# A change to a kernel

A Trainium2 kernel in Tile. Each change is traced through the code before it is run; then its result is given, and at the end why.

## The inputs

From the reference program:

~~~python
kernel_name = 'mk_hybrid_d1_jaxref_r4_695f6b'
~~~

The reference program's inputs, by name, type and shape:

~~~text
L0_attn_a_x: float32 [8, 512, 256]
L0_attn_a_Wp1: float32 [256, 256]
L0_attn_a_bp1: float32 [256]
L0_attn_a_Wp2: float32 [256, 256]
L0_attn_a_bp2: float32 [256]
L0_attn_a_conv_w: float32 [256, 256]
L0_attn_a_conv_b: float32 [256]
L0_attn_a_Wa: float32 [256, 256]
L0_attn_a_ba: float32 [256]
L0_attn_a_Wx: float32 [256, 256]
L0_attn_a_bx: float32 [256]
L0_attn_a_Lam: float32 [256]
L0_attn_a_Wp3: float32 [256, 256]
L0_attn_a_bp3: float32 [256]
L0_attn_b_x_re: float32 [512]
L0_attn_b_x_im: float32 [512]
L0_attn_b_nu_log: float32 [512]
L0_attn_b_theta_log: float32 [512]
L0_attn_b_gamma_log: float32 [512]
L0_attn_b_B_re: float32 [512, 256]
L0_attn_b_B_im: float32 [512, 256]
L0_attn_b_C_re: float32 [256, 512]
L0_attn_b_C_im: float32 [256, 512]
L0_attn_b_D: float32 [256, 256]
L0_ffn_qweights: int32 [6, 256, 256]
L0_ffn_scales: float32 [6, 256, 16]
L0_ffn_biases: float32 [6, 256]
L0_ffn_lora_a: float32 [6, 32, 256]
L0_ffn_lora_b: float32 [6, 256, 32]
L0_ffn_ln_gamma: float32 [3, 256]
L0_ffn_ln_beta: float32 [3, 256]
~~~

## The kernel

This version passes the check below.

~~~python
import heapq
from contextlib import ExitStack
import numpy as np
import concourse.bass as bass
import concourse.tile as tile
from concourse import mybir
from concourse._compat import with_exitstack
from concourse.masks import make_identity
F32 = mybir.dt.float32
F32R = mybir.dt.float32r
I32 = mybir.dt.int32
AF = mybir.ActivationFunctionType
ALU = mybir.AluOpType
PSUM = bass.MemoryType.PSUM
P = 128
D = 256
NCH = 8
TOK = 512
EPS = 1e-5
RING = {"sm": 64, "hh": 4, "gh": 4, "z": 5, "t2": 27, "bst": 2, "bmv": 2, "bve": 2, "rq_i": 2, "rq_j": 2, "rq_t": 4, "rq_y": 4}
K = dict(GRP=4, AG=2, NY=4, NW=2, TA=15.0, TF=5.8, TB=4.2, DE=6.0, DG=7.0, DS=1.1, DM=10.0, OF=6.0, OB=0.0, O1=0.0, LOCK=0, SP=0.05, SA=0.1, SD=0.1, SG=0.1,
         n0=-14.0, n1=-6.0, hs=-4.0, gs=-3.0, a0=-8.0, a1=-2.0, a2=7.8, a3=10.4, a4=13.0, a5=15.0, a6=7.0, a7=10.0,
         e_cl="G", e_m="V", e_mh="V", e_ml="G", e_ch="V", e_s="G", e_sl="V", e_hl="G", e_hh="A", e_sq2="G", e_w="G", e_wh="A", V4N=0, V4F=0, e_xh="G", p0=6.0, p1=14.0, p2=90.0, p3=60.0)
for _k in K:
    globals()[_k] = K[_k]
VECS = ["bp1", "bp2", "conv_b", "ba", "bx", "Lam", "bp3",
        "b0", "b1", "b2", "b3", "b4", "b5", "g0", "g1", "g2", "e0", "e1", "e2",
        "x_re", "x_im", "theta", "nu", "gam"]
VW = [2] * 19 + [4] * 5
VOFF = dict(zip(VECS, np.cumsum([0] + VW[:-1]).tolist()))
VN = sum(VW)
INV_2PI = 0x28be60db9391054a7f09d5f47d4d377036d8a5664f10e4107f9458eaf7aef158
def turn_parts(e):
    f = (INV_2PI << e) % (1 << 256)
    return [float(((f >> (256 - 12 * (i + 1))) & 0xFFF) / 2.0 ** (12 * (i + 1))) for i in range(3)]
class Buf:
    def __init__(self, pool, tag, slots, shape, dtype, name):
        self.pool, self.tag, self.slots, self.shape, self.dtype, self.name = pool, tag, slots, tuple(shape), dtype, name
        self.parts = self.shape[1] if len(self.shape) == 3 else 1
        self.tile, self.last = None, [None] * self.parts
        self.readers = [[] for _ in range(self.parts)]
        self.first, self.users = None, 0
    def get(self):
        if self.tile is None:
            self.tile = self.pool.tile(list(self.shape), self.dtype, tag=self.tag, bufs=max(self.slots, 1), name=self.name)
        return self.tile
class View:
    def __init__(self, buf, steps=(), shape=None, parts=None, whole=True):
        self.buf, self.steps, self.whole = buf, steps, whole
        self.shape = buf.shape if shape is None else shape
        self.parts = range(buf.parts) if parts is None else parts
    def __getitem__(self, idx):
        shape = np.broadcast_to(np.int8(0), self.shape)[idx].shape
        parts = self.parts
        if self.whole and self.buf.parts > 1 and isinstance(idx, tuple) and len(idx) > 1:
            k = idx[1]
            parts = [k] if isinstance(k, int) else list(range(self.buf.parts))[k]
        return View(self.buf, self.steps + (lambda a: a[idx],), shape, parts, False)
    def bitcast(self, dt):
        return View(self.buf, self.steps + (lambda a: a.bitcast(dt),), self.shape, self.parts, self.whole)
    def as_shape(self, *free):
        names = "abc"[:len(self.shape) - 1]
        new = "xyz"[:len(free)]
        flat = "p " + " ".join(names) + " -> p (" + " ".join(names) + ")"
        split = "p (" + " ".join(new) + ") -> p " + " ".join(new)
        dims = dict(zip(new, free))
        return View(self.buf, self.steps + (lambda a: a.rearrange(flat).rearrange(split, **dims),),
                    (self.shape[0],) + free, self.parts, False)
    def ap(self):
        a = self.buf.get()
        for f in self.steps:
            a = f(a)
        return a
class Op:
    __slots__ = "port i eng method args kw dur table phase deps nblock succ allocs frees start end".split()
class Program:
    def __init__(self, nc, tc):
        self.nc, self.tc, self.ops = nc, tc, []
        self.engines = {"PE": nc.tensor, "ACT": nc.scalar, "DVE": nc.vector, "POOL": nc.gpsimd, "SP": nc.sync}
        self.phase, self.table = 0, None
        self.tags = {}
    def engine(self, name):
        program = self
        class Proxy:
            def __getattr__(self, method):
                return lambda *a, **k: program.add(name, method, a, k)
        return Proxy()
    def add(self, eng, method, args, kw):
        o = Op()
        o.i, o.eng, o.method, o.args, o.kw = len(self.ops), eng, method, args, kw
        o.dur = duration(eng, method, args, kw)
        o.table = TABLE.get(args[2]) if method == "activation" else None
        if o.table and o.table != self.table:
            self.table, self.phase = o.table, self.phase + 1
        o.phase = self.phase if o.table else None
        deps, o.allocs = set(), []
        o.succ, o.frees = [], []
        views = [v for v in list(args) + list(kw.values()) if isinstance(v, View)]
        for n, v in enumerate(views):
            write = v is args[0]
            b = v.buf
            if b.first is None:
                assert write, (method, b.name)
                b.first = o
                if b.slots:
                    o.allocs.append(b)
            elif b.slots:
                deps.add(b.first)
            for p in v.parts:
                if b.last[p] is not None:
                    deps.add(b.last[p])
                if write:
                    deps.update(b.readers[p])
        for v in views:
            for p in v.parts:
                if v is args[0]:
                    v.buf.last[p], v.buf.readers[p] = o, []
                else:
                    v.buf.readers[p].append(o)
        for b in {v.buf for v in views}:
            if b.slots:
                b.users += 1
                o.frees.append(b)
        deps.discard(o)
        o.deps = deps
        for d in deps:
            d.succ.append(o)
        o.nblock = len(deps)
        o.port = LOCK and (eng == "POOL" or (eng == "DVE" and not any(in_psum(v) for v in views) and
                                             (len(views) > 2 or method in ("tensor_copy", "tensor_scalar"))))
        self.ops.append(o)
    def schedule(self):
        free_at = {e: 0.0 for e in self.engines}
        slack = {"PE": SP, "ACT": SA, "DVE": SD, "POOL": SG, "SP": 0.0}
        port = 0.0
        slots, order = {}, {}
        for o in self.ops:
            for b in o.allocs:
                slots.setdefault(b.tag, [0.0] * b.slots)
                order.setdefault(b.tag, []).append(b)
        for q in order.values():
            q.reverse()
        left, ended = {}, {}
        phases = {}
        for o in self.ops:
            if o.phase is not None:
                phases[o.phase] = phases.get(o.phase, 0) + 1
        phase, table, dma, warm = 1, None, 0.0, 3.4
        ready = {e: [] for e in self.engines}
        for o in self.ops:
            if o.nblock == 0:
                ready[o.eng].append(o)
        done = []
        while len(done) < len(self.ops):
            best = None
            for e, q in ready.items():
                cand, lim = [], None
                for o in q:
                    if o.phase is not None and o.phase != phase:
                        continue
                    t = free_at[e]
                    if o.port:
                        t = max(t, port)
                    for d in o.deps:
                        t = max(t, d.end + LATENCY[d.eng, e])
                    if o.table and o.table != table:
                        t += SWITCH
                    ok = True
                    for b in o.allocs:
                        n = len(slots[b.tag])
                        if n == 0 or b not in order[b.tag][-n:]:
                            ok = False
                            break
                        t = max(t, min(slots[b.tag]))
                    if ok:
                        cand.append((t, o))
                if not cand:
                    continue
                lim = min(t for t, _ in cand) + slack[e]
                t, o = min(((t, o) for t, o in cand if t <= lim), key=lambda x: x[1].i)
                if best is None or (t, o.i) < (best[0], best[1].i):
                    best = (t, o)
            assert best is not None, "no instruction can go on"
            t, o = best
            ready[o.eng].remove(o)
            dur = o.dur
            if o.eng == "PE":
                if t - free_at["PE"] > 2.6:
                    warm = t + 3.4
                if t < warm:
                    dur *= 2
            o.start, o.end = t, t + dur
            if o.port:
                port = o.end
            if o.eng == "SP":
                free_at["SP"] = t + 0.48
                dma = max(dma, t + 1.1) + o.dur
                o.end = dma
            else:
                free_at[o.eng] = o.end
            if o.table:
                table = o.table
                phases[o.phase] -= 1
                while phases.get(phase) == 0:
                    phase += 1
            for b in o.allocs:
                order[b.tag].remove(b)
                q = slots[b.tag]
                q.remove(min(q))
                left[b] = b.users
            for b in o.frees:
                left[b] -= 1
                ended[b] = max(ended.get(b, 0.0), o.end)
                if left[b] == 0:
                    slots[b.tag].append(ended[b] + 0.2)
            for s in o.succ:
                s.nblock -= 1
                if s.nblock == 0:
                    ready[s.eng].append(s)
            done.append(o)
        self.time = max(o.end for o in done)
        return sorted(done, key=lambda o: o.start)
    def write(self):
        table = None
        done = self.schedule()
        with self.tc.manual_schedule():
            for o in done:
                if o.table and o.table != table:
                    table = o.table
                    self.nc.scalar.preload_act_table_set(table)
                args = [a.ap() if isinstance(a, View) else a for a in o.args]
                kw = {k: a.ap() if isinstance(a, View) else a for k, a in o.kw.items()}
                getattr(self.engines[o.eng], o.method)(*args, **kw)
TABLE = {AF.Gelu: "gelu_and_others", AF.Tanh: "gelu_and_others", AF.Exp: "natural_log_exp_and_others",
         AF.Ln: "natural_log_exp_and_others", AF.Sqrt: "sqrt_and_others", AF.Sin: "trig_and_small"}
SWITCH = 1.28
LATENCY = {(a, b): 0.2 for a in ("PE", "ACT", "DVE", "POOL", "SP") for b in ("PE", "ACT", "DVE", "POOL", "SP")}
LATENCY.update({("ACT", "ACT"): 0.153, ("ACT", "DVE"): 0.142, ("ACT", "PE"): 0.28, ("ACT", "POOL"): 0.17, ("DVE", "DVE"): 0.127,
                ("DVE", "PE"): 0.256, ("DVE", "POOL"): 0.155, ("PE", "PE"): 0.0, ("POOL", "ACT"): 0.08, ("POOL", "DVE"): 0.074,
                ("POOL", "POOL"): 0.097, ("SP", "PE"): 1.0, ("SP", "DVE"): 0.9, ("SP", "ACT"): 1.0, ("SP", "POOL"): 1.0})
def in_psum(v):
    return isinstance(v, View) and v.buf.tag in ("y", "w", "v")
def duration(eng, method, args, kw):
    out = args[0]
    n = int(np.prod(out.shape[1:]))
    if eng == "SP":
        return n * out.shape[0] * 4 / 3.6e5
    if eng == "PE":
        if method == "transpose":
            return 0.107
        r = args[1].buf.dtype
        return max(n * (4 if r is F32 else 1) / 2400.0, 0.11) + 0.003
    psum = any(in_psum(v) for v in list(args) + list(kw.values()))
    if eng == "ACT":
        ptrs = sum(isinstance(kw.get(k), View) for k in ("scale", "bias"))
        return 0.094 + n / 1200.0 - 0.04 * psum + 0.093 * ptrs
    if eng == "DVE":
        if method == "bn_stats":
            return 0.335
        if method == "tensor_reduce":
            return 0.602
        if method == "tensor_scalar" and any(isinstance(a, View) for a in args[2:]):
            return 0.12 + n / 1250.0
        if method == "scalar_tensor_tensor" and psum:
            return 0.13 + n / 960.0
        if method in ("tensor_copy", "tensor_scalar", "tensor_single_scalar") and not psum:
            return 0.067 + n / 1920.0
        return 0.067 + n / 960.0
    if method == "tensor_tensor":
        return 0.147 + n / 475.0
    return 0.17 + n / 1000.0
@with_exitstack
def hybrid_kernel(ctx: ExitStack, tc: tile.TileContext, x_tok, x_cm, w_a, c_t, q_t, sc, la, b_nat, bc_t, d_t, vecs, out):
    F0 = NCH * TA + OF
    B0 = F0 + 3 * NCH * TF + OB
    F1 = B0 + NCH * TB + O1
    nc = tc.nc
    prog = Program(nc, tc)
    V, G, A, T, S = E_ = [prog.engine(e) for e in ("DVE", "POOL", "ACT", "PE", "SP")]
    EN = dict(zip("VGATS", E_))
    const = ctx.enter_context(tc.tile_pool(name="const", bufs=1))
    ring = ctx.enter_context(tc.tile_pool(name="ring", bufs=1))
    psum = ctx.enter_context(tc.tile_pool(name="psum", bufs=1, space=PSUM))
    uid = [0]
    def nm(s):
        uid[0] += 1
        return f"{s}_{uid[0]}"
    def ctile(shape, dt, name):
        return View(Buf(const, name, 0, shape, dt, name))
    def rtile(tag, dt=F32, shape=(P, 2, TOK)):
        return View(Buf(ring, tag, RING[tag], shape, dt, nm(tag)))
    def half(dt=F32, shape=(P, TOK)):
        return rtile("t2", dt, shape)
    def stile(shape=(P, 2, D), dt=F32):
        return half(dt, shape)
    def lo_tiles():
        return [half(F32R), half(F32R)]
    def bank(tag, bufs):
        return View(Buf(psum, tag, bufs, (P, TOK), F32, nm(tag)))
    def ybank():
        return bank("y", NY)
    def wbank():
        return bank("w", NW)
    def vbank():
        return bank("v", 8 - NY - NW)
    def act(out_ap, in_ap, func, **kw):
        A.activation(out_ap, in_ap, func, **kw)
    vec = ctile([P, VN], F32, "vec")
    X = [ctile([P, 2, TOK], F32, f"X{c}") for c in range(NCH)]
    H = [ctile([P, 2, TOK], F32, f"H{c}") for c in range(NCH)]
    def col(name, j, n=1):
        return vec[:, VOFF[name] + j: VOFF[name] + j + n]
    def load_w(src, shape=(P, 2, D), dt=F32):
        t = stile(shape, dt)
        S.dma_start(t, src)
        return t
    def load_x(c):
        S.dma_start(X[c].as_shape(4, D), x_tok[c])
    WH, WL = {}, {}
    def split(dst_h, dst_l, src, eng_h=V, eng_l=G):
        if eng_h is A:
            A.activation(dst_h, src, AF.Copy)
        else:
            eng_h.tensor_copy(dst_h, src)
        if isinstance(dst_l, list):
            for k, d in enumerate(dst_l):
                eng_l.tensor_tensor(d, src[:, k, :], dst_h[:, k, :], ALU.subtract)
        else:
            eng_l.tensor_tensor(dst_l, src, dst_h, ALU.subtract)
    def wtiles(name):
        if name in "p1 p2c a x p3".split():
            WH[name], WL[name] = half(F32R, (P, 2, D)), half(F32R, (P, 2, D))
        else:
            WH[name], WL[name] = ctile([P, 2, D], F32R, f"wh_{name}"), ctile([P, 2, D], F32R, f"wl_{name}")
    def weight(name, src, eng_h=V, eng_l=G):
        wtiles(name)
        split(WH[name], WL[name], src, eng_h, eng_l)
    def weight_half(name, k, src):
        if name not in WH:
            wtiles(name)
        A.activation(WH[name][:, k, :], src, AF.Copy)
        V.tensor_tensor(WL[name][:, k, :], src, WH[name][:, k, :], ALU.subtract)
    ident = ctile([P, P], F32, "ident")
    make_identity(nc, ident.buf.get())
    ident.buf.first = ident
    ones_r = ctile([P, P], F32R, "ones_r")
    V.memset(ones_r.bitcast(F32), 1.0 / D)
    ones_f = ctile([P, P], F32, "ones_f")
    V.memset(ones_f, 1.0 / D)
    eps_t = ctile([P, 1], F32, "eps")
    V.memset(eps_t, EPS)
    CE = [1.9875691500E-4, 1.3981999507E-3, 8.3334519073E-3, 4.1665795894E-2, 1.6666665459E-1, 5.0000001201E-1]
    LOG2E, LN2A, LN2B = 1.44269504088896341, 0.693359375, -2.12194440e-4
    MAGIC = 12582912.0
    sm_n = [0]
    def sm(n, dt=F32):
        sm_n[0] += 1
        return View(Buf(ring, "sm", RING["sm"], (P, n), dt, nm("sm")))
    def sfloor(v, n, eng):
        r, g, o = sm(n), sm(n), sm(n)
        eng.tensor_scalar(r, v, MAGIC, -MAGIC, ALU.add, ALU.add)
        V.tensor_tensor(g, r, v, ALU.is_gt)
        eng.tensor_tensor(o, r, g, ALU.subtract)
        return o
    def pow2(k, n, eng):
        t = sm(n, I32)
        eng.tensor_scalar(t, k, 127.0, 8388608.0, ALU.add, ALU.mult)
        return t.bitcast(F32)
    def exp_cols(src, n, eng):
        x = sm(n)
        eng.tensor_scalar(x, src, -87.0, 88.0, ALU.max, ALU.min)
        v = sm(n)
        eng.tensor_scalar(v, x, LOG2E, 0.5, ALU.mult, ALU.add)
        k = sfloor(v, n, eng)
        r = sm(n)
        V.scalar_tensor_tensor(r, k, -LN2A, x, ALU.mult, ALU.add)
        r2 = sm(n)
        V.scalar_tensor_tensor(r2, k, -LN2B, r, ALU.mult, ALU.add)
        z = sm(n)
        eng.tensor_tensor(z, r2, r2, ALU.mult)
        y = sm(n)
        eng.tensor_scalar(y, r2, CE[0], CE[1], ALU.mult, ALU.add)
        for c in CE[2:]:
            t = sm(n)
            eng.tensor_tensor(t, y, r2, ALU.mult)
            y = sm(n)
            eng.tensor_scalar(y, t, c, 1.0, ALU.add, ALU.mult)
        t = sm(n)
        eng.tensor_tensor(t, y, z, ALU.mult)
        u = sm(n)
        eng.tensor_tensor(u, t, r2, ALU.add)
        p = pow2(k, n, eng)
        o = sm(n)
        V.scalar_tensor_tensor(o, u, 1.0, p, ALU.add, ALU.mult)
        return o
    def exp_cols_fma(src, n, eng):
        def fma(a, b, c):
            o = sm(n)
            for j in range(n):
                A.activation(o[:, j:j + 1], a[:, j:j + 1], AF.Identity,
                             scale=b[:, j:j + 1] if not isinstance(b, float) else b,
                             bias=c[:, j:j + 1])
            return o
        def cst(v):
            t = sm(n)
            eng.memset(t, v)
            return t
        x = sm(n)
        eng.tensor_scalar(x, src, -87.0, 88.0, ALU.max, ALU.min)
        v = fma(x, LOG2E, cst(0.5))
        k = sfloor(v, n, eng)
        r = fma(k, -LN2A, x)
        r = fma(k, -LN2B, r)
        z = sm(n)
        eng.tensor_tensor(z, r, r, ALU.mult)
        y = cst(CE[0])
        for c in CE[1:]:
            y = fma(y, r, cst(c))
        y = fma(y, z, r)
        p = pow2(k, n, eng)
        o = sm(n)
        V.scalar_tensor_tensor(o, y, 1.0, p, ALU.add, ALU.mult)
        return o
    def mm3(ps, name, xh, xl, mt):
        sl = slice(mt * P, (mt + 1) * P)
        wh, wl = WH[name], WL[name]
        seq = [(w, xh[:, k, :], k) for k in range(2) for w in (wh, wl)] + [(wh, xl[k], k) for k in range(2)]
        for n, (w, x, k) in enumerate(seq):
            T.matmul(ps, w[:, k, sl], x, start=n == 0, stop=n == len(seq) - 1)
    bc = ctile([P, 2], F32, "bc")
    kk = ctile([P, 2], F32, "kk")
    hba = ctile([P, 4], F32, "hba")
    def recurrent_prep():
        yield -30
        load_x(0)
        wp2 = load_w(w_a[1])
        cwt = load_w(c_t)
        S.dma_start(vec, vecs)
        wp1 = load_w(w_a[0])
        load_x(1)
        wa, wx = load_w(w_a[2]), load_w(w_a[3])
        yield -4
        for mt in range(2):
            ps = vbank()
            for h in range(2):
                T.matmul(ps[:, :D], wp2[:, h, mt * P:(mt + 1) * P], cwt[:, h, :], start=h == 0, stop=h == 1)
            weight_half("p2c", mt, ps[:, :D])
        for mt in range(2):
            ps = vbank()
            for h in range(2):
                T.matmul(ps[:, :1], cwt[:, h, mt * P:(mt + 1) * P], col("bp2", h), start=h == 0, stop=h == 1)
            V.tensor_tensor(bc[:, mt:mt + 1], ps[:, :1], col("conv_b", mt), ALU.add)
        yield 0.1
        weight("p1", wp1, A, V)
        yield 2.6
        V.tensor_scalar(hba, col("ba", 0, 4), 0.5, 1.0, ALU.mult, ALU.mult)
        weight("a", wa, A, G)
        yield 3.6
        weight("x", wx, A, G)
        yield 4
        w3 = load_w(w_a[4])
        for c in range(2, NCH):
            load_x(c)
        yield 12
        lamv = col("Lam", 0, 2)
        nl = sm(2)
        V.tensor_scalar(nl, lamv, -1.0, 1.0, ALU.mult, ALU.mult)
        na = sm(2)
        V.tensor_tensor(na, nl, lamv, ALU.min)
        ex = exp_cols(na, 2, V)
        den = sm(2)
        V.tensor_scalar(den, ex, 2.0, 1.0, ALU.add, ALU.mult)
        rden = sm(2)
        V.reciprocal(rden, den)
        sq_ = sm(2)
        V.tensor_tensor(sq_, ex, rden, ALU.mult)
        s2 = sm(2)
        V.tensor_tensor(s2, sq_, sq_, ALU.mult)
        acc = sm(2)
        V.memset(acc, 1.0 / 17)
        for d in (15, 13, 11, 9, 7, 5, 3, 1):
            t = sm(2)
            V.tensor_tensor(t, acc, s2, ALU.mult)
            acc = sm(2)
            V.tensor_scalar(acc, t, 1.0 / d, 1.0, ALU.add, ALU.mult)
        lp = sm(2)
        V.scalar_tensor_tensor(lp, acc, 2.0, sq_, ALU.mult, ALU.mult)
        sp = sm(2)
        V.scalar_tensor_tensor(sp, nl, 0.0, lp, ALU.max, ALU.add)
        V.tensor_scalar(kk, sp, -4.0, 1.0, ALU.mult, ALU.mult)
        yield 16
        V.tensor_scalar(w3, w3, 0.5, 1.0, ALU.mult, ALU.mult)
        weight("p3", w3, A, G)
    def rsqrt_cols(v, n, eng):
        sh, y0 = rtile("rq_i", I32, (P, n)), rtile("rq_j", I32, (P, n))
        eng.tensor_single_scalar(sh, v.bitcast(I32), 1, op=ALU.arith_shift_right)
        eng.tensor_scalar(y0, sh, -1.0, 1597463007.0, ALU.mult, ALU.add)
        y = y0.bitcast(F32)
        for i in range(3):
            t = rtile("rq_t", F32, (P, n))
            V.scalar_tensor_tensor(t, y, -0.5, y, ALU.mult, ALU.mult)
            u = rtile("rq_t", F32, (P, n))
            eng.tensor_tensor(u, t, v, ALU.mult)
            w = rtile("rq_y", F32, (P, n))
            V.scalar_tensor_tensor(w, u, 1.5, y, ALU.add, ALU.mult)
            y = w
        return y
    def pair_at(c, at):
        return (c // AG * AG + AG - 1) * TA + at + (c % AG) * 1.0
    def recurrent(c):
        t0 = c * TA
        yield t0 + a0
        t = X[c].as_shape(4, D)
        st = rtile("bst", F32, (P, 4, 6))
        mv = rtile("bmv", F32, (P, 4, 2))
        for s in range(4):
            V.bn_stats(st[:, s, :], t[:, s, :])
            V.bn_aggr(mv[:, s, :], st[:, s, :])
        ve = rtile("bve", F32, (P, 4))
        V.tensor_scalar(ve, mv[:, :, 1], EPS, 1.0, ALU.add, ALU.mult)
        rs = rsqrt_cols(ve, 4, V)
        for s in range(4):
            V.tensor_scalar(t[:, s, :], t[:, s, :], mv[:, s, 0:1], rs[:, s:s + 1], ALU.subtract, ALU.mult)
        yield t0 + a1
        xh, xl = rtile("hh", F32R), lo_tiles()
        for k in range(2):
            ps = vbank()
            for s in range(4):
                T.transpose(ps[:, s * P:(s + 1) * P], t[:, s, k * P:(k + 1) * P], ident)
            A.activation(xh[:, k, :], ps, AF.Copy)
            V.tensor_tensor(xl[k], ps, xh[:, k, :], ALU.subtract)
        S.dma_start(X[c], x_cm[c])
        yield t0
        xc = rtile("z")
        for mt in range(2):
            y = ybank()
            mm3(y, "p2c", xh, xl, mt)
            A.activation(xc[:, mt, :], y, AF.Relu, bias=bc[:, mt:mt + 1])
        ch, cl = rtile("gh", F32R), lo_tiles()
        split(ch, cl, xc, EN[e_ch], EN[e_cl])
        yield t0 + 2.6
        for mt in range(2):
            y = ybank()
            mm3(y, "p1", xh, xl, mt)
            act(H[c][:, mt, :], y, AF.Gelu, bias=col("bp1", mt))
        yield t0 + a2
        tr = rtile("hh")
        for mt in range(2):
            y = ybank()
            mm3(y, "a", ch, cl, mt)
            act(tr[:, mt, :], y, AF.Tanh, bias=hba[:, mt:mt + 1], scale=0.5)
        yield t0 + a3
        for mt in range(2):
            y = ybank()
            mm3(y, "x", ch, cl, mt)
            ti = half()
            act(ti, y, AF.Tanh, bias=hba[:, 2 + mt:3 + mt], scale=0.5)
            V.scalar_tensor_tensor(xc[:, mt, :], ti, 1.0, xc[:, mt, :], ALU.add, ALU.mult)
        yield pair_at(c, a4)
        for mt in range(2):
            act(tr[:, mt, :], tr[:, mt, :], AF.Exp, bias=kk[:, mt:mt + 1], scale=kk[:, mt:mt + 1])
        w = rtile("gh")
        G.tensor_tensor(w, tr, tr, ALU.mult)
        V.tensor_scalar(w, w, 1.0, 0.0, ALU.min, ALU.max)
        yield pair_at(c, a5)
        act(w, w, AF.Sqrt, scale=-1.0, bias=1.0)
        V.tensor_tensor(xc, xc, w, ALU.mult)
        for mt in range(2):
            V.tensor_tensor_scan(w[:, mt, :], tr[:, mt, :], xc[:, mt, :], 0.0, ALU.mult, ALU.add)
        yield pair_at(c, a5) + (c % AG) * TA + a6
        EN[e_m].tensor_tensor(xc, H[c], w, ALU.mult)
        mh, ml = rtile("gh", F32R), lo_tiles()
        split(mh, ml, xc, EN[e_mh], EN[e_ml])
        yield pair_at(c, a5) + (c % AG) * TA + a7
        for mt in range(2):
            y = wbank()
            mm3(y, "p3", mh, ml, mt)
            V.scalar_tensor_tensor(X[c][:, mt, :], y, col("bp3", mt), X[c][:, mt, :], ALU.add, ALU.add)
    cbias = ctile([P, 6], F32, "cbias")
    def ffn_weight(l):
        q = load_w(q_t[l], dt=I32)
        scb = load_w(sc[l])
        lab = load_w(la[l], (32, 2, D))
        lat, lbt = lab[:, 0, :], lab[:, 1, :]
        w = stile()
        V.tensor_scalar(w, q, -7.5, 1.0 / 7.5, ALU.add, ALU.mult)
        EN[e_w].tensor_tensor(w, w, scb, ALU.mult)
        for k in range(2):
            ps = vbank()
            T.matmul(ps[:, :D], lat[:, k * P:(k + 1) * P], lbt, start=True, stop=True)
            V.tensor_tensor(w[:, k, :], w[:, k, :], ps[:, :D], ALU.add)
        if l % 2 == 0:
            m = sm(2)
            V.tensor_reduce(m, w, axis=mybir.AxisListType.X, op=ALU.add)
            V.tensor_scalar(m, m, 1.0 / D, 1.0, ALU.mult, ALU.mult)
            for k in range(2):
                V.tensor_scalar(w[:, k, :], w[:, k, :], m[:, k:k + 1], 1.0, ALU.subtract, ALU.mult)
            ps = vbank()
            for k in range(2):
                T.matmul(ps[:, :1], ones_f, col(f"b{l}", k), start=k == 0, stop=k == 1)
            for k in range(2):
                V.tensor_tensor(cbias[:, l + k:l + k + 1], col(f"b{l}", k), ps[:, :1], ALU.subtract)
        weight(f"f{l}", w, EN[e_wh], G)
    def mean_of(s_tile):
        ps = vbank()
        T.matmul(ps, ones_f, s_tile, start=True, stop=True)
        return ps
    def var_of(sq, v4):
        s = half()
        EN[e_s].tensor_tensor(s, sq[0], sq[1], ALU.add)
        if v4:
            return [(ones_f, s)]
        sh, sl = half(F32R), half(F32R)
        split(sh, sl, s, V, EN[e_sl])
        return [(ones_r, sh), (ones_r, sl)]
    def rstd_of(parts):
        ps = vbank()
        for n, (w, x) in enumerate(parts):
            T.matmul(ps, w, x, start=n == 0, stop=n == len(parts) - 1)
        l = half()
        act(l, ps, AF.Ln, bias=eps_t)
        act(l, l, AF.Exp, scale=-0.5)
        return l
    def norm_front(c):
        s = half()
        EN[e_xh].tensor_tensor(s, X[c][:, 0, :], X[c][:, 1, :], ALU.add)
        ps = mean_of(s)
        for k in range(2):
            V.tensor_tensor(H[c][:, k, :], X[c][:, k, :], ps, ALU.subtract)
        sq = [half(), half()]
        for k in range(2):
            A.activation(sq[k], H[c][:, k, :], AF.Square)
        return var_of(sq, V4N)
    def norm_back(c, ps):
        r = rstd_of(ps)
        for k in range(2):
            V.tensor_tensor(H[c][:, k, :], H[c][:, k, :], r, ALU.mult)
    def h_split(c):
        hh, hl = rtile("hh", F32R), lo_tiles()
        split(hh, hl, H[c], EN[e_hh], EN[e_hl])
        return hh, hl
    def g_at(t0, n):
        k = n % GRP
        return t0 + (GRP - 1 - k) * TF + DG + k * DS
    def ffn(c, start, last):
        for blk in range(3):
            n = blk * NCH + c
            t0 = start + n * TF
            if blk == 0:
                yield t0 + n0
                ps = norm_front(c)
                yield t0 + n1
                norm_back(c, ps)
            yield t0 + hs
            hh, hl = h_split(c)
            yield t0
            sq = [half(), half()]
            ys = []
            for mt in range(2):
                y = ybank()
                mm3(y, f"f{2 * blk}", hh, hl, mt)
                A.activation(sq[mt], y, AF.Square, bias=cbias[:, 2 * blk + mt:2 * blk + mt + 1])
                ys.append(y)
            ps = var_of(sq, V4F)
            yield t0 + DE
            r = rstd_of(ps)
            z = rtile("z")
            for mt in range(2):
                V.scalar_tensor_tensor(z[:, mt, :], ys[mt], cbias[:, 2 * blk + mt:2 * blk + mt + 1], r, ALU.add, ALU.mult)
            yield g_at(t0, n)
            for mt in range(2):
                act(z[:, mt, :], z[:, mt, :], AF.Gelu, scale=col(f"g{blk}", mt), bias=col(f"e{blk}", mt))
            yield t0 + (GRP - 1) * TF + DM + gs
            gh, gl = rtile("gh", F32R), lo_tiles()
            split(gh, gl, z, V, V)
            dst = H[c]
            if blk == 2:
                G.tensor_tensor(X[c], H[c], X[c], ALU.add)
                dst = X[c]
            yield t0 + (GRP - 1) * TF + DM
            for mt in range(2):
                y = wbank()
                mm3(y, f"f{2 * blk + 1}", gh, gl, mt)
                V.scalar_tensor_tensor(dst[:, mt, :], y, col(f"b{2 * blk + 1}", mt), dst[:, mt, :], ALU.add, ALU.add)
        if last:
            S.dma_start(out[c], X[c])
    cb = ctile([P, 2], F32, "cb")
    def lru_prep():
        mod = exp_cols(exp_neg(exp_cols(col("nu", 0, 4), 4, G)), 4, G)
        gam = exp_cols(col("gam", 0, 4), 4, G)
        g2, g2n = sm(4), sm(4)
        G.tensor_scalar(g2, gam, 2.0, 1.0, ALU.mult, ALU.mult)
        G.tensor_scalar(g2n, gam, -2.0, 1.0, ALU.mult, ALU.mult)
        th = exp_cols_fma(col("theta", 0, 4), 4, G)
        r = th
        parts = []
        for e in range(120, -12, -12):
            d_, dm = sm(4), sm(4)
            G.tensor_scalar(dm, r, 2.0 ** -e, MAGIC, ALU.mult, ALU.add)
            G.tensor_scalar(d_, dm, -MAGIC, 1.0, ALU.add, ALU.mult)
            r2 = sm(4)
            V.scalar_tensor_tensor(r2, d_, -(2.0 ** e), r, ALU.mult, ALU.add)
            parts.append((e, d_))
            r = r2
        tot = sm(4)
        G.tensor_scalar(tot, r, 1.0 / (2.0 * np.pi), 1.0, ALU.mult, ALU.mult)
        def frac(v):
            t, o = sm(4), sm(4)
            G.tensor_scalar(t, v, MAGIC, -MAGIC, ALU.add, ALU.add)
            G.tensor_tensor(o, v, t, ALU.subtract)
            return o
        for e, d_ in parts:
            pa, pb, pc = turn_parts(e)
            for p_ in (pc, pb):
                t = sm(4)
                V.scalar_tensor_tensor(t, d_, p_, tot, ALU.mult, ALU.add)
                tot = t
            a_ = sm(4)
            G.tensor_scalar(a_, d_, pa, 1.0, ALU.mult, ALU.mult)
            t = sm(4)
            G.tensor_tensor(t, frac(a_), tot, ALU.add)
            tot = frac(t)
        yield F0 + p3
        sn, sh_ = sm(4), sm(4)
        act(sn, tot, AF.Sin, scale=2.0 * np.pi)
        act(sh_, tot, AF.Sin, scale=np.pi)
        cs = sm(4)
        V.scalar_tensor_tensor(cs, sh_, -2.0, sh_, ALU.mult, ALU.mult)
        lre, lim = sm(4), sm(4)
        V.scalar_tensor_tensor(lre, cs, 1.0, mod, ALU.add, ALU.mult)
        G.tensor_tensor(lim, sn, mod, ALU.mult)
        xr, xi = col("x_re", 0, 4), col("x_im", 0, 4)
        def mul(a, b):
            t = sm(4)
            G.tensor_tensor(t, a, b, ALU.mult)
            return t
        cre, cim = sm(4), sm(4)
        G.tensor_tensor(cre, mul(lre, xr), mul(lim, xi), ALU.subtract)
        G.tensor_tensor(cim, mul(lre, xi), mul(lim, xr), ALU.add)
        cre2, cim2 = sm(4), sm(4)
        G.tensor_scalar(cre2, cre, 2.0, 1.0, ALU.mult, ALU.mult)
        G.tensor_scalar(cim2, cim, -2.0, 1.0, ALU.mult, ALU.mult)
        dt_ = stile()
        S.dma_start(dt_, d_t)
        acc_c = [vbank(), vbank()]
        acc_m = [ybank(), ybank()]
        n = 0
        for i, cc, gg in ((0, cre2, g2), (1, cim2, g2n)):
            for j in range(2):
                bn, ct = load_w(b_nat[i][:, 2 * j:2 * j + 2]), load_w(bc_t[i][:, 2 * j:2 * j + 2])
                for h in range(2):
                    for jb in range(2):
                        T.matmul(acc_c[jb][:, :1], ct[:, h, jb * P:(jb + 1) * P], cc[:, 2 * j + h:2 * j + h + 1], start=n == 0, stop=n == 7)
                    G.tensor_scalar(ct[:, h, :], ct[:, h, :], gg[:, 2 * j + h:2 * j + h + 1], 1.0, ALU.mult, ALU.mult)
                    for ib in range(2):
                        T.matmul(acc_m[ib][:, :D], bn[:, h, ib * P:(ib + 1) * P], ct[:, h, :], start=n == 0, stop=n == 7)
                    n += 1
        for jb in range(2):
            V.tensor_copy(cb[:, jb:jb + 1], acc_c[jb][:, :1])
        for ib in range(2):
            V.tensor_tensor(dt_[:, ib, :], dt_[:, ib, :], acc_m[ib][:, :D], ALU.add)
        weight("m", dt_)
    def exp_neg(v):
        t = sm(4)
        G.tensor_scalar(t, v, -1.0, 1.0, ALU.mult, ALU.mult)
        return t
    def lru(c):
        t0 = B0 + c * TB
        yield t0 + n0
        ps = norm_front(c)
        yield t0 + n1
        norm_back(c, ps)
        yield t0 + hs
        hh, hl = h_split(c)
        yield t0
        for mt in range(2):
            y = wbank()
            mm3(y, "m", hh, hl, mt)
            V.scalar_tensor_tensor(X[c][:, mt, :], y, cb[:, mt:mt + 1], X[c][:, mt, :], ALU.add, ALU.add)
    def prep():
        for l in range(6):
            yield p0 + l * p1
            ffn_weight(l)
        yield p2
        yield from lru_prep()
    def chunk(c):
        yield from recurrent(c)
        yield from ffn(c, F0, False)
        yield from lru(c)
        yield from ffn(c, F1, True)
    def run(programs):
        heap = [(next(p), i) for i, p in enumerate(programs)]
        heapq.heapify(heap)
        while heap:
            t, i = heapq.heappop(heap)
            try:
                heapq.heappush(heap, (next(programs[i]), i))
            except StopIteration:
                pass
    run([recurrent_prep(), prep()] + [chunk(c) for c in range(NCH)])
    prog.write()
def kernel(**inputs):
    import concourse.bacc as bacc
    from concourse.bass_utils import run_bass_kernel_spmd
    a = {k: np.asarray(v) for k, v in inputs.items()}
    def get(block, name):
        return a[f"L0_{block}_{name}"]
    def rows(w):
        return w.reshape(-1, P, w.shape[-1]).transpose(1, 0, 2)
    def cols(v):
        return v.reshape(-1, P).T
    x = get("attn_a", "x")
    bias, gamma, beta = get("ffn", "biases"), get("ffn", "ln_gamma"), get("ffn", "ln_beta")
    parts = {n: get("attn_a", n) for n in ("bp1", "bp2", "conv_b", "ba", "bx", "Lam", "bp3")}
    parts.update({f"b{i}": bias[i] for i in range(6)})
    parts.update({f"g{i}": gamma[i] for i in range(3)})
    parts.update({f"e{i}": beta[i] for i in range(3)})
    parts.update({"x_re": get("attn_b", "x_re"), "x_im": get("attn_b", "x_im"), "theta": get("attn_b", "theta_log"),
                  "nu": get("attn_b", "nu_log"), "gam": get("attn_b", "gamma_log")})
    ins = {
        "x_tok": x.reshape(NCH, 4, P, D).transpose(0, 2, 1, 3),
        "x_cm": x.reshape(NCH, TOK, 2, P).transpose(0, 3, 2, 1),
        "w_a": np.stack([rows(get("attn_a", "Wp1").T), rows(get("attn_a", "Wp2")), rows(get("attn_a", "Wa").T),
                         rows(get("attn_a", "Wx").T), rows(get("attn_a", "Wp3").T)]),
        "c_t": rows(get("attn_a", "conv_w").T),
        "q_t": np.stack([rows(w.T) for w in get("ffn", "qweights")]),
        "sc": np.stack([rows(np.repeat(w, 16, axis=1).T) for w in get("ffn", "scales")]),
        "la": np.stack([get("ffn", "lora_a"), get("ffn", "lora_b").transpose(0, 2, 1)], axis=2),
        "b_nat": np.stack([rows(get("attn_b", "B_re")), rows(get("attn_b", "B_im"))]),
        "bc_t": np.stack([rows(get("attn_b", "C_re").T), rows(get("attn_b", "C_im").T)]),
        "d_t": rows(get("attn_b", "D").T),
        "vecs": np.concatenate([cols(parts[n]) for n in VECS], axis=1),
    }
    nc = bacc.Bacc("TRN2", target_bir_lowering=False, num_devices=1)
    arrays = {f"in_{n}": np.ascontiguousarray(v) for n, v in ins.items()}
    args = [nc.dram_tensor(n, v.shape, mybir.dt.from_np(v.dtype), kind="ExternalInput").ap() for n, v in arrays.items()]
    args.append(nc.dram_tensor("out_0", (NCH, P, 2, TOK), F32, kind="ExternalOutput").ap())
    with tile.TileContext(nc) as tc:
        hybrid_kernel(tc, *args)
    r = run_bass_kernel_spmd(nc, [arrays], core_ids=[0])
    y = r.results[0]["out_0"]
    return np.ascontiguousarray(y.transpose(0, 3, 2, 1).reshape(NCH, TOK, D))
~~~

## The check

Each version is built for the chip and then run in the instruction-level simulator with its race detector on. The run must end, and the outputs must be finite and agree with the reference within bounds. A version can fail by a data race, a semaphore race, a deadlock, NaN or inf, wrong values, a read of memory that it has not written, or a refusal by the build. The simulator fills memory that was never written with NaN and refuses most reads of bytes that still belong to an earlier tile. Tile gives a tile its slot at its first write; tiles of one tag take their slots in the order in which the code first writes them, while other ready work may be reordered; a deadlock over slots is found when the kernel is built.

## Change 1, to the kernel above

~~~diff
--- before.py
+++ after.py
@@ -17,10 +17,10 @@
 NCH = 8
 TOK = 512
 EPS = 1e-5
-RING = {"sm": 64, "hh": 4, "gh": 4, "z": 5, "t2": 27, "bst": 2, "bmv": 2, "bve": 2, "rq_i": 2, "rq_j": 2, "rq_t": 4, "rq_y": 4}
-K = dict(GRP=4, AG=2, NY=4, NW=2, TA=15.0, TF=5.8, TB=4.2, DE=6.0, DG=7.0, DS=1.1, DM=10.0, OF=6.0, OB=0.0, O1=0.0, LOCK=0, SP=0.05, SA=0.1, SD=0.1, SG=0.1,
+RING = {"sm": 48, "sb": 12, "hh": 4, "gh": 4, "z": 5, "t2": 27, "bst": 2, "bmv": 2, "bve": 2, "rq_i": 2, "rq_j": 2, "rq_t": 4, "rq_y": 4}
+K = dict(GRP=4, AG=2, NY=4, NW=1, TA=15.0, TF=5.8, TB=4.2, DE=6.0, DG=7.0, DS=1.1, DM=10.0, OF=6.0, OB=0.0, O1=0.0, LOCK=0, SP=0.05, SA=0.1, SD=0.1, SG=0.1,
          n0=-14.0, n1=-6.0, hs=-4.0, gs=-3.0, a0=-8.0, a1=-2.0, a2=7.8, a3=10.4, a4=13.0, a5=15.0, a6=7.0, a7=10.0,
-         e_cl="G", e_m="V", e_mh="V", e_ml="G", e_ch="V", e_s="G", e_sl="V", e_hl="G", e_hh="A", e_sq2="G", e_w="G", e_wh="A", V4N=0, V4F=0, e_xh="G", p0=6.0, p1=14.0, p2=90.0, p3=60.0)
+         e_cl="G", e_m="V", e_mh="V", e_ml="G", e_ch="V", e_s="G", e_sl="V", e_hl="G", e_hh="A", e_sq2="G", e_w="G", e_wh="A", V4N=0, V4F=0, e_xh="G", e_xr="G", e_xn="V", p0=6.0, p1=14.0, p2=90.0, p3=60.0)
 for _k in K:
     globals()[_k] = K[_k]
 VECS = ["bp1", "bp2", "conv_b", "ba", "bx", "Lam", "bp3",
@@ -66,6 +66,8 @@
         dims = dict(zip(new, free))
         return View(self.buf, self.steps + (lambda a: a.rearrange(flat).rearrange(split, **dims),),
                     (self.shape[0],) + free, self.parts, False)
+    def rearrange(self, pattern, shape, **dims):
+        return View(self.buf, self.steps + (lambda a: a.rearrange(pattern, **dims),), shape, self.parts, False)
     def ap(self):
         a = self.buf.get()
         for f in self.steps:
@@ -300,9 +302,9 @@
     def ybank():
         return bank("y", NY)
     def wbank():
-        return bank("w", NW)
+        return View(Buf(psum, "w", NW, (P, 2, TOK), F32, nm("w")))
     def vbank():
-        return bank("v", 8 - NY - NW)
+        return bank("v", 8 - NY - 2 * NW)
     def act(out_ap, in_ap, func, **kw):
         A.activation(out_ap, in_ap, func, **kw)
     vec = ctile([P, VN], F32, "vec")
@@ -355,7 +357,8 @@
     sm_n = [0]
     def sm(n, dt=F32):
         sm_n[0] += 1
-        return View(Buf(ring, "sm", RING["sm"], (P, n), dt, nm("sm")))
+        tag = "sm" if n <= 10 else "sb"
+        return View(Buf(ring, tag, RING[tag], (P, n), dt, nm(tag)))
     def sfloor(v, n, eng):
         r, g, o = sm(n), sm(n), sm(n)
         eng.tensor_scalar(r, v, MAGIC, -MAGIC, ALU.add, ALU.add)
@@ -429,6 +432,7 @@
             T.matmul(ps, w[:, k, sl], x, start=n == 0, stop=n == len(seq) - 1)
     bc = ctile([P, 2], F32, "bc")
     kk = ctile([P, 2], F32, "kk")
+    exps = ctile([P, 8], F32, "exps")
     hba = ctile([P, 4], F32, "hba")
     def recurrent_prep():
         yield -30
@@ -465,9 +469,12 @@
         lamv = col("Lam", 0, 2)
         nl = sm(2)
         V.tensor_scalar(nl, lamv, -1.0, 1.0, ALU.mult, ALU.mult)
-        na = sm(2)
-        V.tensor_tensor(na, nl, lamv, ALU.min)
-        ex = exp_cols(na, 2, V)
+        ein = sm(10)
+        V.tensor_tensor(ein[:, 0:2], nl, lamv, ALU.min)
+        V.tensor_copy(ein[:, 2:10], col("nu", 0, 8))
+        eout = exp_cols(ein, 10, V)
+        V.tensor_copy(exps, eout[:, 2:10])
+        ex = eout[:, 0:2]
         den = sm(2)
         V.tensor_scalar(den, ex, 2.0, 1.0, ALU.add, ALU.mult)
         rden = sm(2)
@@ -519,8 +526,14 @@
         ve = rtile("bve", F32, (P, 4))
         V.tensor_scalar(ve, mv[:, :, 1], EPS, 1.0, ALU.add, ALU.mult)
         rs = rsqrt_cols(ve, 4, V)
+        if e_xn == "A":
+            nb = rtile("rq_y", F32, (P, 4))
+            V.scalar_tensor_tensor(nb, mv[:, :, 0], -1.0, rs, ALU.mult, ALU.mult)
         for s in range(4):
-            V.tensor_scalar(t[:, s, :], t[:, s, :], mv[:, s, 0:1], rs[:, s:s + 1], ALU.subtract, ALU.mult)
+            if e_xn == "A":
+                A.activation(t[:, s, :], t[:, s, :], AF.Identity, scale=rs[:, s:s + 1], bias=nb[:, s:s + 1])
+            else:
+                V.tensor_scalar(t[:, s, :], t[:, s, :], mv[:, s, 0:1], rs[:, s:s + 1], ALU.subtract, ALU.mult)
         yield t0 + a1
         xh, xl = rtile("hh", F32R), lo_tiles()
         for k in range(2):
@@ -573,10 +586,15 @@
         split(mh, ml, xc, EN[e_mh], EN[e_ml])
         yield pair_at(c, a5) + (c % AG) * TA + a7
         for mt in range(2):
-            y = wbank()
+            y = ybank()
             mm3(y, "p3", mh, ml, mt)
             V.scalar_tensor_tensor(X[c][:, mt, :], y, col("bp3", mt), X[c][:, mt, :], ALU.add, ALU.add)
     cbias = ctile([P, 6], F32, "cbias")
+    bsum = ctile([P, 6], F32, "bsum")
+    def bias_sums():
+        V.tensor_copy(bsum[:, 0:2], col("b1", 0, 2))
+        for i in (1, 2):
+            V.tensor_tensor(bsum[:, 2 * i:2 * i + 2], bsum[:, 2 * i - 2:2 * i], col(f"b{2 * i + 1}", 0, 2), ALU.add)
     def ffn_weight(l):
         q = load_w(q_t[l], dt=I32)
         scb = load_w(sc[l])
@@ -600,6 +618,12 @@
                 T.matmul(ps[:, :1], ones_f, col(f"b{l}", k), start=k == 0, stop=k == 1)
             for k in range(2):
                 V.tensor_tensor(cbias[:, l + k:l + k + 1], col(f"b{l}", k), ps[:, :1], ALU.subtract)
+            if l:
+                for mt in range(2):
+                    ps = vbank()
+                    for k in range(2):
+                        T.matmul(ps[:, :1], w[:, k, mt * P:(mt + 1) * P], bsum[:, l - 2 + k:l - 1 + k], start=k == 0, stop=k == 1)
+                    V.tensor_tensor(cbias[:, l + mt:l + mt + 1], cbias[:, l + mt:l + mt + 1], ps[:, :1], ALU.add)
         weight(f"f{l}", w, EN[e_wh], G)
     def mean_of(s_tile):
         ps = vbank()
@@ -673,53 +697,58 @@
             yield t0 + (GRP - 1) * TF + DM + gs
             gh, gl = rtile("gh", F32R), lo_tiles()
             split(gh, gl, z, V, V)
-            dst = H[c]
             if blk == 2:
-                G.tensor_tensor(X[c], H[c], X[c], ALU.add)
-                dst = X[c]
+                EN[e_xr].tensor_tensor(X[c], H[c], X[c], ALU.add)
             yield t0 + (GRP - 1) * TF + DM
+            y = wbank()
             for mt in range(2):
-                y = wbank()
-                mm3(y, f"f{2 * blk + 1}", gh, gl, mt)
-                V.scalar_tensor_tensor(dst[:, mt, :], y, col(f"b{2 * blk + 1}", mt), dst[:, mt, :], ALU.add, ALU.add)
+                mm3(y[:, mt, :], f"f{2 * blk + 1}", gh, gl, mt)
+            if blk < 2:
+                V.tensor_tensor(H[c], y, H[c], ALU.add)
+            else:
+                for mt in range(2):
+                    V.scalar_tensor_tensor(X[c][:, mt, :], y[:, mt, :], bsum[:, 4 + mt:5 + mt], X[c][:, mt, :], ALU.add, ALU.add)
         if last:
             S.dma_start(out[c], X[c])
     cb = ctile([P, 2], F32, "cb")
     def lru_prep():
-        mod = exp_cols(exp_neg(exp_cols(col("nu", 0, 4), 4, G)), 4, G)
-        gam = exp_cols(col("gam", 0, 4), 4, G)
+        neg = sm(4)
+        G.tensor_scalar(neg, exps[:, 0:4], -1.0, 1.0, ALU.mult, ALU.mult)
+        mod, gam = exp_cols(neg, 4, G), exps[:, 4:8]
         g2, g2n = sm(4), sm(4)
         G.tensor_scalar(g2, gam, 2.0, 1.0, ALU.mult, ALU.mult)
         G.tensor_scalar(g2n, gam, -2.0, 1.0, ALU.mult, ALU.mult)
         th = exp_cols_fma(col("theta", 0, 4), 4, G)
+        places = range(120, -12, -12)
+        n = 4 * len(places)
+        table = sm(3 * n)
+        for i, e in enumerate(places):
+            for j, p_ in enumerate(turn_parts(e)):
+                G.memset(table[:, j * n + 4 * i:j * n + 4 * i + 4], p_)
+        digit = sm(n)
         r = th
-        parts = []
-        for e in range(120, -12, -12):
-            d_, dm = sm(4), sm(4)
+        for i, e in enumerate(places):
+            d_, dm = digit[:, 4 * i:4 * i + 4], sm(4)
             G.tensor_scalar(dm, r, 2.0 ** -e, MAGIC, ALU.mult, ALU.add)
             G.tensor_scalar(d_, dm, -MAGIC, 1.0, ALU.add, ALU.mult)
             r2 = sm(4)
             V.scalar_tensor_tensor(r2, d_, -(2.0 ** e), r, ALU.mult, ALU.add)
-            parts.append((e, d_))
             r = r2
-        tot = sm(4)
-        G.tensor_scalar(tot, r, 1.0 / (2.0 * np.pi), 1.0, ALU.mult, ALU.mult)
-        def frac(v):
-            t, o = sm(4), sm(4)
+        def frac(v, n):
+            t, o = sm(n), sm(n)
             G.tensor_scalar(t, v, MAGIC, -MAGIC, ALU.add, ALU.add)
             G.tensor_tensor(o, v, t, ALU.subtract)
             return o
-        for e, d_ in parts:
-            pa, pb, pc = turn_parts(e)
-            for p_ in (pc, pb):
-                t = sm(4)
-                V.scalar_tensor_tensor(t, d_, p_, tot, ALU.mult, ALU.add)
-                tot = t
-            a_ = sm(4)
-            G.tensor_scalar(a_, d_, pa, 1.0, ALU.mult, ALU.mult)
-            t = sm(4)
-            G.tensor_tensor(t, frac(a_), tot, ALU.add)
-            tot = frac(t)
+        pr = [sm(n) for _ in range(3)]
+        for j in range(3):
+            G.tensor_tensor(pr[j], digit, table[:, j * n:(j + 1) * n], ALU.mult)
+        s1, s2 = sm(n), sm(n)
+        G.tensor_tensor(s1, pr[2], frac(pr[1], n), ALU.add)
+        G.tensor_tensor(s2, s1, frac(pr[0], n), ALU.add)
+        tot, tot2 = sm(4), sm(4)
+        V.tensor_reduce(tot, s2.rearrange("p (e s) -> p s e", (P, 4, len(places)), s=4), axis=mybir.AxisListType.X, op=ALU.add)
+        V.scalar_tensor_tensor(tot2, r, 1.0 / (2.0 * np.pi), tot, ALU.mult, ALU.add)
+        tot = frac(tot2, 4)
         yield F0 + p3
         sn, sh_ = sm(4), sm(4)
         act(sn, tot, AF.Sin, scale=2.0 * np.pi)
@@ -760,10 +789,6 @@
         for ib in range(2):
             V.tensor_tensor(dt_[:, ib, :], dt_[:, ib, :], acc_m[ib][:, :D], ALU.add)
         weight("m", dt_)
-    def exp_neg(v):
-        t = sm(4)
-        G.tensor_scalar(t, v, -1.0, 1.0, ALU.mult, ALU.mult)
-        return t
     def lru(c):
         t0 = B0 + c * TB
         yield t0 + n0
@@ -774,10 +799,12 @@
         hh, hl = h_split(c)
         yield t0
         for mt in range(2):
-            y = wbank()
+            y = ybank()
             mm3(y, "m", hh, hl, mt)
             V.scalar_tensor_tensor(X[c][:, mt, :], y, cb[:, mt:mt + 1], X[c][:, mt, :], ALU.add, ALU.add)
     def prep():
+        yield p0
+        bias_sums()
         for l in range(6):
             yield p0 + l * p1
             ffn_weight(l)
~~~

### Trace

1. Hunks in order.
   - `RING`: "sm" goes from 64 to 48 slots, and a new tag "sb" gets 12. `NW` goes from 2 to 1. `e_xr` and `e_xn` are new.
   - `View.rearrange` is new.
   - `wbank` becomes a (P, 2, 512) F32 tile, and `vbank` gets `8 - NY - 2 * NW` slots.
   - `sm` picks tag "sb" when n > 10.
   - `exps` [P, 8] is a new constant, filled from a 10-column exp in `recurrent_prep`.
   - The normalisation in `recurrent` gains an ACT variant.
   - The p3 and m matmuls take `ybank`.
   - `bsum` and `bias_sums` are new, and `cbias` gains a matmul term.
   - The ffn output uses one two-bank `w` tile. b1 and b3 leave H.
   - `lru_prep` computes its digits in 44-column tiles and a 132-column table.
   - `exp_neg` is removed. `prep` calls `bias_sums` first.

2. PSUM space. "y" has 4 banks. "w" has 1 slot of 2 x 512 x 4 = 4096 B, which is 2 banks. "v" has 8 - 4 - 2 = 2 banks. The total is 8 banks, or 16 KiB. Each matmul writes `y[:, mt, :]`, which is 2 KiB, so the one-bank limit holds. `V.tensor_tensor(H[c], y, H[c], ALU.add)` reads both banks, but only one input is in PSUM, which the Trainium skill allows on VectorE. It also says that trn2 can read several banks in one instruction. Closed.

3. Can the "y" ring run dry with p3 and m in it? An ffn block holds two banks from t0 to t0 + 6, and blocks start 5.8 apart, so at most 4 are held in program order.
   - p3 for c=6 comes at 105 + 15 + 10 = 130, when only block 0 (126 to 132) holds banks.
   - p3 for c=7 comes at 121 + 15 + 10 = 146, when only block 3 (143.4 to 149.4) holds them.
   - The first lru chunk is at 265.2, while block 23 (259.4 to 265.4) holds two.
   - `lru_prep` resumes at 186 and takes two beside block 10's two, which makes 4.
   
   The test `b not in order[b.tag][-n:]` keeps slots for the earlier tiles. No cycle over "y". The single "w" slot is taken, read and released inside one segment, so it closes too.

4. The "sb" tiles. `range(120, -12, -12)` gives 120, 108, ..., 0, which is 11 places, so n = 44. The "sb" tiles are `table` (132 columns), `digit`, three `pr`, two pairs in `frac`, `s1` and `s2`: 11 tiles for 12 slots, so none waits for reuse. In "sm", `mod`, `g2`, `g2n`, `r` and a few temporaries live at once, far below 48.

5. Are all table and digit bytes written before they are read? The memset slices `j*n + 4*i` run from 0 (i=0, j=0) through 64 (i=5, j=1) to 128..132 (i=10, j=2), so they fill 132 columns. `digit` is filled at 4*i, from 0 to 40..44. `pr` reads follow through the buffer's `last`. The rearranged view of `s2` has shape (P, 4, 11), reduced over the innermost axis into `tot` (P, 4). Closed.

6. Does the new phase sum keep its precision? `frac(pr[0])` and `frac(pr[1])` lie in [-0.5, 0.5], and `pr[2]` is tiny. Eleven terms sum to about 11 at most, so fp32 rounding is near 1e-6 of a turn. `frac(tot2, 4)` brings the result back to half a turn before Sin. The closing line is `tot = frac(tot2, 4)`.

7. The shared exp. `col("nu", 0, 8)` reads nu and then gam, which are adjacent at the end of VECS with width 4 each. `ein` columns 0:2 and 2:10 are both written before `exp_cols`. `exps` is copied at program time 12, and `lru_prep` reads it after 90. The names agree with the columns: 0:4 is nu, 4:8 is gam.

8. The moved biases. `bsum` holds b1, b1+b3 and b1+b3+b5 in its three pairs. For l=2, `bsum[:, l - 2 + k : l - 1 + k]` reads columns 0 and 1. For l=4 it reads 2 and 3. The matmul contracts input rows k of the already centred `w`, so its output needs no further centring, and it lands in `cbias[:, l + mt]`. The last block adds `bsum[:, 4 + mt:5 + mt]`, restoring all three biases in X. `bias_sums` runs at p0 = 6, after `vec` is loaded at -30. The algebra closes.

9. SBUF space is close, so it is summed in bytes per partition. Const pool:
   - X and H: 16 x 4096 = 65536.
   - wh and wl of f0..f5 and m: 14 x 2048 = 28672.
   - `ident`, `ones_r`, `ones_f`: 1536.
   - `vec`: VN = 19 x 2 + 5 x 4 = 58 columns, 232 B.
   - `eps` 4, `bc` 8, `kk` 8, `exps` 32, `hba` 16, `cbias` 24, `bsum` 24, `cb` 8: 124.
   
   Sum: 96100.

10. Ring pool:
    - hh 4 x 4096 and gh 4 x 4096: 32768.
    - z 5 x 4096 = 20480.
    - t2 27 x 2048 = 55296.
    - sm 48 x 40 = 1920, since a slot takes the largest tile of its tag, now 10 columns.
    - sb 12 x 528 = 6336, since the largest is the 132-column `table`.
    - bst 192, bmv 64, bve 32, rq_i and rq_j 64, rq_t and rq_y 128: 480.
    
    Sum: 117280. Together with step 9 this is 213380 B before any padding.

11. The limit. The Trainium skill's SBUF page gives trn2 224 KiB active per partition, less 16 KiB of descriptor scratch, so about 208 KiB, or 212992 B. The sum is 388 B above that unpadded. With each tile padded to 32 B, sm becomes 48 x 64 = 3072 and the small tiles round up (vec 256, eight small constants 256, small rings 704), for a total of 215104, which is 2112 B over.

12. Does the kernel before the change fit by the same count? There sm was 64 x 32 = 2048, with no sb, `exps` or `bsum`. That is 215104 - 3072 - 6528 - 64 + 2048 = 207488, which leaves 5504 B. The change adds 7616 B. The count agrees with the version that passes, and the overflow comes from the new "sb" ring and the wider "sm" slots. One reservation: should only the 11 used "sb" slots be reserved, the padded sum is still 214560. The page's limit is approximate, so a slightly larger real limit would let it through.

13. Weighing. Ordering, bank counts, slot counts, bias algebra and first writes all close. The remaining fault is space: the pools need 215104 B against about 212992 B. Allocation happens during the build, before any run, and does not depend on the schedule. The forecast is a refusal for lack of SBUF, with doubt only over the exact limit.

Verdict before the run: the build refuses it (chance of passing: 36 in 100).

### Result

The version was refused by the build.

~~~text
ValueError: Not enough space for pool "ring" with 116.0625 kb per partition, max_allocated=0 in MemoryType.SB. There was 113.84375 kb per partition left
  Pool allocated at kernel.py:284
  line 866, in kernel: hybrid_kernel(tc, *args)
~~~

## Trying a fix

Steps 10 to 12 found this. Ring "ring" asks 116.0625 kb, or 118848 B, with 113.84375 kb, or 116576 B, left: 2272 B short. The 528 B `table` widens all twelve "sb" slots; taking that single tile out of the ring saves enough and keeps the change.

~~~diff
--- before.py
+++ after.py
@@ -722,5 +722,5 @@
         places = range(120, -12, -12)
         n = 4 * len(places)
-        table = sm(3 * n)
+        table = ctile([P, 3 * n], F32, "table")
         for i, e in enumerate(places):
             for j, p_ in enumerate(turn_parts(e)):
~~~

The widest "sb" tile becomes 44 columns, 176 B padded to 192, so the ring falls by 12 x 352 = 4224 B to 114624 B. The constant `table` takes 544 B, leaving 116032 B, so 1408 B stay free. Dependencies through `last` still order its memsets before the products. The ten remaining "sb" tiles fit 12 slots. What remains is a numerical or ordering fault that the refusal hid, such as in the two-bank `w` tile or the rearranged reduce. Chance of passing: 88 in 100.

The patched version passed the check.

The run confirms that moving `table` to the const pool makes the pools fit, and that the rest of the change passes the check. The patched version was not run on a chip. It cures the fault and gives up no part of the change and no overlap; 544 B stay reserved for `table` throughout. The code offers another place too: a borrowed 2048 B "t2" tile could hold the table. No run tried that.

## Why change 1 failed

Slots of one tag are sized to the largest tile; that rule is Tile's. A wide tile therefore costs its width once for each slot of its tag, however briefly it lives. Before the change the digits of `lru_prep` lay in 4-column tiles, and the widest "sm" tile was padded to 32 B a slot, so the ring fitted.

On a chip. The build refuses this version, so no program exists and nothing reaches a chip.

The trace in hindsight. The forecast was right. Steps 10 and 11 decided it: the ring's padded parts recount to the message's figure to the byte. Step 11's "2112 B over" is 160 B short of the 2272 B that the message gives. Step 12's "leaves 5504 B" shares that offset and would be 5344 if the same space was left then. The 160 B come from the taken or reserved space beside the ring, which the printed lines do not itemise; step 12's growth of 7616 B recounts correctly. The doubt over the exact limit is settled: the real room is slightly smaller, not larger. The patched version keeps the lines on banks, phases and biases as the change wrote them; its one edited line gives `table` a place in the const pool.

To carry over. When a change adds a tag, widens the largest tile of a tag or changes its slot count, multiply the largest padded tile by that tag's slot count and add up the pools against the SBUF left.
